# Earlier load of the segment keys into SBUF, and a partition-major DRAM layout for the per-edge maxima

A Trainium2 kernel in raw Bass, reviewed for correctness before it was run.

## The reference

~~~python
import numpy as np
import jax
import jax.numpy as jnp
def _softmax(x, axis=-1):
    return jax.nn.softmax(x, axis=axis)
def _gelu(x):
    return jax.nn.gelu(x, approximate=True)
def _silu(x):
    return jax.nn.silu(x)
def _sigmoid(x):
    return jax.nn.sigmoid(x)
def _layernorm(x, axis=-1, eps=1e-05):
    m = jnp.mean(x, axis=axis, keepdims=True)
    v = jnp.var(x, axis=axis, keepdims=True)
    return (x - m) / jnp.sqrt(v + eps)
def _scatter_add(tgt, idx, src, axis=0):
    return tgt.at[idx].add(src)
def _segment_sum(src, seg, n):
    return jax.ops.segment_sum(src, seg, n)
kernel_name = 'mk_gnn_preln_d2_gnn_r8_747c07'
def setup_inputs(seed: int=0):
    np.random.seed(seed)
    _w = jnp.asarray
    def _rec_inputs():
        import jax
        import jax.numpy as jnp
        _gk = jax.random.key(seed)
        x = -0.0005121 + 1.001 * jax.random.normal(jax.random.fold_in(_gk, 1), (12500, 64), jnp.float32)
        src = jax.random.randint(jax.random.fold_in(_gk, 2), (200000,), 0, 12500, jnp.int32)
        dst = jax.random.randint(jax.random.fold_in(_gk, 3), (200000,), 0, 12500, jnp.int32)
        _o = jnp.argsort(dst, stable=True)
        src = src[_o]
        dst = dst[_o]
        edge_attr_64 = 0.000102155 + 1.00015 * jax.random.normal(jax.random.fold_in(_gk, 11), (200000, 64), jnp.float32)
        return (x, src, dst, edge_attr_64)
    x, src, dst, edge_attr_64 = _rec_inputs()
    def _L0_gnn_setup():
        import jax, jax.numpy as jnp
        import numpy as np
        N, E, F, H, ED = (6250, 62500, 64, 4, 64)
        NEG_SLOPE = 0.2
        BN_EPS = 1e-05
        SM_EPS = 1e-16
        def gatv2_layer(x, edge_index, edge_attr, W_l, b_l, W_r, b_r, W_e, att, bias, gamma, beta):
            n = x.shape[0]
            x_l = (x @ W_l + b_l).reshape(n, H, F)
            x_r = (x @ W_r + b_r).reshape(n, H, F)
            src0, dst0 = (edge_index[0], edge_index[1])
            cnt = jax.ops.segment_sum(jnp.ones((edge_attr.shape[0],), x.dtype), dst0, num_segments=n)
            loop_attr = jax.ops.segment_sum(edge_attr, dst0, num_segments=n) / jnp.maximum(cnt, 1.0)[:, None]
            src = jnp.concatenate([src0, jnp.arange(n, dtype=src0.dtype)])
            dst = jnp.concatenate([dst0, jnp.arange(n, dtype=dst0.dtype)])
            ea = jnp.concatenate([edge_attr, loop_attr], axis=0)
            e_emb = (ea @ W_e).reshape(-1, H, F)
            m = jax.nn.leaky_relu(x_l[src] + x_r[dst] + e_emb, NEG_SLOPE)
            alpha = jnp.einsum('ehf,hf->eh', m, att)
            amax = jax.ops.segment_max(alpha, dst, num_segments=n)
            ex = jnp.exp(alpha - amax[dst])
            denom = jax.ops.segment_sum(ex, dst, num_segments=n)
            alpha = ex / (denom[dst] + SM_EPS)
            out = jax.ops.segment_sum(x_l[src] * alpha[..., None], dst, num_segments=n)
            out = out.mean(axis=1) + bias
            mu = out.mean(axis=0)
            var = out.var(axis=0)
            out = gamma * (out - mu) * jax.lax.rsqrt(var + BN_EPS) + beta
            return jax.nn.relu(out)
        key = jax.random.key(seed)
        ks = jax.random.split(key, 12)
        s = 1.0 / np.sqrt(F)
        se = 1.0 / np.sqrt(ED)
        return {'x': jax.random.normal(ks[0], (N, F), jnp.float32), 'edge_index': jax.random.randint(ks[1], (2, E), 0, N, jnp.int32), 'edge_attr': jax.random.normal(ks[2], (E, ED), jnp.float32), 'W_l': jax.random.normal(ks[3], (F, H * F), jnp.float32) * s, 'b_l': jnp.zeros((H * F,), jnp.float32), 'W_r': jax.random.normal(ks[4], (F, H * F), jnp.float32) * s, 'b_r': jnp.zeros((H * F,), jnp.float32), 'W_e': jax.random.normal(ks[5], (ED, H * F), jnp.float32) * se, 'att': jax.random.normal(ks[6], (H, F), jnp.float32) * s, 'bias': jnp.zeros((F,), jnp.float32), 'gamma': jnp.ones((F,), jnp.float32), 'beta': jnp.zeros((F,), jnp.float32)}
    _L0_gnn_all = _L0_gnn_setup()
    _L0_gnn_in = {k: v for k, v in _L0_gnn_all.items() if k in ('W_l', 'b_l', 'W_r', 'b_r', 'W_e', 'att', 'bias', 'gamma', 'beta')}
    del _L0_gnn_all
    def _L1_gnn_setup():
        import jax, jax.numpy as jnp
        import numpy as np
        N_NODES = 12500
        N_EDGES = 150000
        DIM_IN = 64
        DIM_OUT = 64
        key = jax.random.key(seed)
        k_x, k_e, k_wl, k_wr = jax.random.split(key, 4)
        x = jax.random.normal(k_x, (N_NODES, DIM_IN), dtype=jnp.float32)
        edge_index = jax.random.randint(k_e, (2, N_EDGES), 0, N_NODES, dtype=jnp.int64)
        scale = 1.0 / np.sqrt(DIM_IN)
        w_l = jax.random.uniform(k_wl, (DIM_OUT, DIM_IN), dtype=jnp.float32, minval=-scale, maxval=scale)
        w_r = jax.random.uniform(k_wr, (DIM_OUT, DIM_IN), dtype=jnp.float32, minval=-scale, maxval=scale)
        b = jnp.zeros((DIM_OUT,), dtype=jnp.float32)
        return {'x': x, 'edge_index': edge_index, 'w_l': w_l, 'w_r': w_r, 'b': b}
    _L1_gnn_all = _L1_gnn_setup()
    _L1_gnn_in = {k: v for k, v in _L1_gnn_all.items() if k in ('w_l', 'w_r', 'b')}
    del _L1_gnn_all
    return {'x': x, 'src': src, 'dst': dst, 'edge_attr_64': edge_attr_64, 'L0_gnn_W_l': _L0_gnn_in['W_l'], 'L0_gnn_b_l': _L0_gnn_in['b_l'], 'L0_gnn_W_r': _L0_gnn_in['W_r'], 'L0_gnn_b_r': _L0_gnn_in['b_r'], 'L0_gnn_W_e': _L0_gnn_in['W_e'], 'L0_gnn_att': _L0_gnn_in['att'], 'L0_gnn_bias': _L0_gnn_in['bias'], 'L0_gnn_gamma': _L0_gnn_in['gamma'], 'L0_gnn_beta': _L0_gnn_in['beta'], 'L1_gnn_w_l': _L1_gnn_in['w_l'], 'L1_gnn_w_r': _L1_gnn_in['w_r'], 'L1_gnn_b': _L1_gnn_in['b']}
def reference(x, src, dst, edge_attr_64, L0_gnn_W_l, L0_gnn_b_l, L0_gnn_W_r, L0_gnn_b_r, L0_gnn_W_e, L0_gnn_att, L0_gnn_bias, L0_gnn_gamma, L0_gnn_beta, L1_gnn_w_l, L1_gnn_w_r, L1_gnn_b):
    import jax
    import jax.numpy as jnp
    def _L0_gnn_ref(x, edge_index, edge_attr, W_l, b_l, W_r, b_r, W_e, att, bias, gamma, beta):
        import jax, jax.numpy as jnp
        import numpy as np
        N, E, F, H, ED = (6250, 62500, 64, 4, 64)
        NEG_SLOPE = 0.2
        BN_EPS = 1e-05
        SM_EPS = 1e-16
        def gatv2_layer(x, edge_index, edge_attr, W_l, b_l, W_r, b_r, W_e, att, bias, gamma, beta):
            n = x.shape[0]
            x_l = (x @ W_l + b_l).reshape(n, H, F)
            x_r = (x @ W_r + b_r).reshape(n, H, F)
            src0, dst0 = (edge_index[0], edge_index[1])
            cnt = jax.ops.segment_sum(jnp.ones((edge_attr.shape[0],), x.dtype), dst0, num_segments=n)
            loop_attr = jax.ops.segment_sum(edge_attr, dst0, num_segments=n) / jnp.maximum(cnt, 1.0)[:, None]
            src = jnp.concatenate([src0, jnp.arange(n, dtype=src0.dtype)])
            dst = jnp.concatenate([dst0, jnp.arange(n, dtype=dst0.dtype)])
            ea = jnp.concatenate([edge_attr, loop_attr], axis=0)
            e_emb = (ea @ W_e).reshape(-1, H, F)
            m = jax.nn.leaky_relu(x_l[src] + x_r[dst] + e_emb, NEG_SLOPE)
            alpha = jnp.einsum('ehf,hf->eh', m, att)
            amax = jax.ops.segment_max(alpha, dst, num_segments=n)
            ex = jnp.exp(alpha - amax[dst])
            denom = jax.ops.segment_sum(ex, dst, num_segments=n)
            alpha = ex / (denom[dst] + SM_EPS)
            out = jax.ops.segment_sum(x_l[src] * alpha[..., None], dst, num_segments=n)
            out = out.mean(axis=1) + bias
            mu = out.mean(axis=0)
            var = out.var(axis=0)
            out = gamma * (out - mu) * jax.lax.rsqrt(var + BN_EPS) + beta
            return jax.nn.relu(out)
        return gatv2_layer(x, edge_index, edge_attr, W_l, b_l, W_r, b_r, W_e, att, bias, gamma, beta)
    def _L1_gnn_ref(x, edge_index, w_l, w_r, b):
        import jax, jax.numpy as jnp
        import numpy as np
        N_NODES = 12500
        N_EDGES = 150000
        DIM_IN = 64
        DIM_OUT = 64
        src = edge_index[0]
        dst = edge_index[1]
        n = x.shape[0]
        msgs = x[src]
        summed = jax.ops.segment_sum(msgs, dst, num_segments=n)
        deg = jax.ops.segment_sum(jnp.ones((msgs.shape[0],), dtype=x.dtype), dst, num_segments=n)
        mean_aggr = summed / jnp.maximum(deg, 1.0)[:, None]
        out = mean_aggr @ w_l.T + x @ w_r.T + b
        return out
    edge_index = jnp.stack([src, dst])
    h = jnp.maximum(_layernorm(x, axis=-1), 0.0)
    x = x + _L0_gnn_ref(h, edge_index, edge_attr_64, L0_gnn_W_l, L0_gnn_b_l, L0_gnn_W_r, L0_gnn_b_r, L0_gnn_W_e, L0_gnn_att, L0_gnn_bias, L0_gnn_gamma, L0_gnn_beta)
    h = jnp.maximum(_layernorm(x, axis=-1), 0.0)
    x = x + _L1_gnn_ref(h, edge_index, L1_gnn_w_l, L1_gnn_w_r, L1_gnn_b)
    return x
_drawn_inputs = setup_inputs
def setup_inputs(seed=0):
    import zlib
    import numpy as np
    out = dict(_drawn_inputs(seed))
    spreads = {'L0_gnn_b_l': (0.0, 0.463),
     'L0_gnn_b_r': (0.0, 0.458),
     'L0_gnn_bias': (0.0, 0.8),
     'L0_gnn_gamma': (1.0, 0.2),
     'L0_gnn_beta': (0.0, 0.1),
     'L1_gnn_b': (0.0, 0.1)}
    factors = {}
    for name, (base, spread) in spreads.items():
        noise = np.random.default_rng([zlib.crc32(name.encode()), seed]).standard_normal(out[name].shape)
        drawn = base * np.exp(spread * noise) if base else spread * noise
        out[name] = jnp.asarray(drawn.astype(out[name].dtype))
    for name, factor in factors.items():
        out[name] = (out[name] * factor).astype(out[name].dtype)
    return out
~~~

## The kernel before

This version passed the check below.

Parts that the change does not touch are left out, as marked.

~~~python
import numpy as np
N, E, F, H = 12500, 200000, 64, 4
NB = 98
NP = NB * 128
NT = 1563
NS = 1664
G = 128
NIT = NS // G
NHALF = NS // 16
WC = 66
MC = H * WC
AC = 329
CH = NS * 128 // 32
BIGNEG = -1.0e30
def build(nc, x, src_t, dst_t, dfirst, ea, w_l, b_l, w_r, b_r, w_e, rep, bias, v_l, v_r, cst, trow, out):
    import concourse.bass as bass
    from concourse import mybir
    f32, bf16, i32 = mybir.dt.float32, mybir.dt.bfloat16, mybir.dt.int32
    ALU, ACT, AX = mybir.AluOpType, mybir.ActivationFunctionType, mybir.AxisListType
    ds = bass.ds
    V, A, P, Q, S = nc.vector, nc.scalar, nc.tensor, nc.gpsimd, nc.sync
    def sb(name, shape, dt=f32):
        return nc.alloc_sbuf_tensor(name, shape, dt).ap()
    def dram(name, shape, dt=f32):
        return nc.dram_tensor(name, shape, dt, kind="Internal").ap()
    BIG = sb("BIG", [128, 26000 + NS * 4])
    AL = sb("AL", [128, NS * 4])
    LM = BIG[:, 26000:26000 + NS * 4]
    X0, SCR = BIG[:, 0:NB * F], BIG[:, NB * F:2 * NB * F]
    def tab(k):
        return BIG[:, 12560 + k * NS:12560 + (k + 1) * NS]
    X = AL[:, 0:NB * F]
    C = sb("C", [128, 128 + 128 + 13 + 2])
    ident, iota, sidx, padm = C[:, 0:128], C[:, 128:256], C[:, 256:269], C[:, 269:270]
    pidx = C[:, 270:271]
    Wz = sb("Wz", [128, MC])
    Wzs = sb("Wzs", [128, MC])
    Wr = sb("Wr", [128, 2, MC])
    Wb = BIG[0:1, 32070:32070 + 2 * MC].rearrange("p (t c) -> p t c", c=MC)
    a8 = sb("a8", [128, MC])
    REP = sb("REP", [128, 256 + 192])
    W2 = sb("W2", [128, F])
    Wl2 = sb("Wl2", [128, 2, F])
    allone = sb("allone", [128, 128])
    ones = allone[0:1, :]
    zall = sb("zall", [128, 16, 2, F])
    zo = sb("zo", [128, 2, 256])
    tmp = sb("tmp", [128, MC])
    oh = sb("oh", [128, 4, 4, 128])
    mS = sb("mS", [128, 4, 16], i32)
    mR = sb("mR", [128, 4, 16])
    alq = sb("alq", [128, 2, 64])
    lmS = sb("lmS", [128, 4, 64])
    sm = sb("sm", [128, 17, NB])
    bT = sm.rearrange("p k b -> p (k b)")[0:1, 0:NS].bitcast(i32)
    sc2 = sb("sc2", [128, 3])
    rc = sb("rc", [128, NB])
    rb = sb("rb", [128, 12, AC])
    rbf_ = rb.rearrange("p s c -> p (s c)")
    rB = rbf_[:, 0:2048].bitcast(bf16).rearrange("p (h s e) -> p h s e", h=2, e=128)
    ohT = rbf_[:, 2048:3072].rearrange("p (q s n) -> p q s n", q=2, n=128)
    hw = rbf_[:, 0:2048].rearrange("p (g h f) -> p g h f", h=4, f=F)
    PS = nc.alloc_psum_tensor("PS", [128, 8, 512], f32).ap()
    hD = dram("hD", [NP, F])
    h2D = dram("h2D", [NP, F])
    keyD = dram("keyD", [1, NS * 128 + 2])
    metaS = dram("metaS", [NHALF + 2, 128, 16], i32)
    metaR = dram("metaR", [NHALF + 2, 128, 16])
    relD = dram("relD", [NHALF + 1, 16 * 128], bf16)
    tabD = dram("tabD", [3, NS], i32)
    zD = dram("zD", [NS // 4, 128, 8 * F])
    lmD = dram("lmD", [NHALF + 2, 128, 64])
    class Tick:
        def __init__(self, name):
            self.s, self.n = nc.alloc_semaphore(name), 0
        def on(self, ins, k=1):
            ins.then_inc(self.s, k)
            self.n += k
            return ins
        def wait(self, *engines):
            for e in engines:
                e.wait_ge(self.s, self.n)
    class Flow:
        def __init__(self, name):
            self.s, self.n, self.eng = nc.alloc_semaphore(name), 0, None
        def take(self, eng, k=1):
            assert self.eng in (None, eng)
            self.eng = eng
            self.n += k
            eng.wait_ge(self.s, self.n)
        def close(self):
            if self.n:
                self.eng.wait_ge(self.s, self.n).then_inc(self.s, -self.n)
            self.n, self.eng = 0, None
    def take1(eng, sem):
        eng.wait_ge(sem, 1).then_inc(sem, -1)
    def close(*flows):
        for f in flows:
            f.close()
    sv, sa, sp, sg = Tick("sv"), Tick("sa"), Tick("sp"), Tick("sg")
    nsem = [0]
    def dsem():
        nsem[0] += 1
        return Tick(f"d{nsem[0]}")
    def dma(eng, o, i, t):
        t.on(eng.dma_start(o, i), 16)
    def v(ins):
        sv.on(ins)
        sv.wait(V)
    def barrier():
        nc.all_engine_barrier()
    def bc(ap, shape):
        return ap.to_broadcast(shape)
    dW, dC, dX, dT = dsem(), dsem(), dsem(), dsem()
    X03, X3 = (t.rearrange("p (b f) -> p b f", f=F) for t in (X0, X))
    dF = tab(7)[0:1, 0:NT].bitcast(i32)
    dma(A, dF, dfirst, dT)
    TR = tab(8)[0:1, 0:NT]
    dma(S, TR, trow, dT)
    dma(A, C, cst, dC)
    dT.wait(S)
    dma(S, X03, x.rearrange("(b p) f -> p b f", p=128), dX)
    def by_head(t, rows):
        return t[rows, :].rearrange("p (h c) -> p h c", c=WC)
    Wz4 = by_head(Wz, slice(0, 128))
    Wr4 = Wr.rearrange("p t (h c) -> p t h c", c=WC)
    a84 = by_head(a8, slice(0, 128))
    Wb4 = Wb.rearrange("p t (h c) -> p t h c", c=WC)
    dma(S, REP, rep, dW)
    dma(S, Wz4[0:64, :, 0:F], w_l.rearrange("k (h f) -> k h f", f=F), dW)
    dma(S, Wz4[64:128, :, 0:F], w_e.rearrange("k (h f) -> k h f", f=F), dW)
    sg.on(Q.memset(Wr, 0.0))
    sg.wait(S)
    for t in range(2):
        dma(S, Wr4[64 * t:64 * t + 64, t, :, 0:F], w_r.rearrange("k (h f) -> k h f", f=F), dW)
    dma(S, Wb4[:, 0, :, 0:F], b_l.rearrange("(o h f) -> o h f", o=1, f=F), dW)
    dma(S, Wb4[:, 1, :, 0:F], b_r.rearrange("(o h f) -> o h f", o=1, f=F), dW)
    dma(S, W2[0:64, :], v_l, dW)
    dma(S, W2[64:128, :], v_r, dW)
    for h in range(H):
        dma(S, Wl2[(h % 2) * 64:(h % 2) * 64 + 64, h // 2, :], w_l[:, h * F:(h + 1) * F], dW)
    sg.on(Q.memset(allone, 1.0))
    ONE = tab(1)[:, 0:NT]
    sg.on(Q.memset(ONE, 1.0))
    sg.on(Q.memset(a84[:, :, 64:65], 1.0))
    sg.on(Q.memset(a84[:, :, 65:66], -1.0))
    pad = zall[0:1, 0, 0, 0:1]
    sg.on(Q.memset(pad, -5.0))
    dK = dsem()
    sg.wait(S)
    dma(S, keyD[:, 0:1], pad, dK)
    dma(S, keyD[:, NS * 128 + 1:NS * 128 + 2], pad, dK)
    TB, CMP = tab(0), tab(6)[:, 0:NT]
    dT.wait(V)
# ... lines 155 to 183 left out
    sv.wait(Q, S)
    dG, dB = dsem(), dsem()
    dI = tab(2).bitcast(i32).rearrange("p (k e) -> p k e", e=128)
    sI = tab(3).bitcast(i32).rearrange("p (k e) -> p k e", e=128)
    for k in range(13):
        for o, t in ((dI, dst_t), (sI, src_t)):
            dG.on(Q.indirect_dma_start(o[:, k, :], None, t,
                                       bass.IndirectOffsetOnAxis(tI[:, 0, k:k + 1], 0)), 16)
    with nc.allow_non_contiguous_dma(reason="two small tables, once"):
        for r in range(2):
# ... lines 194 to 220 left out
            dma(S, to[:, b], hout[:, b], t)
    dX.wait(V)
    H0 = AL[:, 0:NB * F]
    H03 = H0.rearrange("p (b f) -> p b f", f=F)
    dH = dsem()
    layernorm_relu(X03, H03, SCR.rearrange("p (b f) -> p b f", f=F), 8, hD, dH)
    dG.wait(V)
    RELf, SF, DFf, V1, V2 = tab(4), tab(5), tab(6), tab(7), tab(8)
    REL, DF = (t.rearrange("p (k e) -> p k e", e=128) for t in (RELf, DFf))
    v(V.tensor_copy(SF, tab(3).bitcast(i32)))
    v(V.tensor_copy(DFf, tab(2).bitcast(i32)))
    for k in range(13):
        sv.on(V.tensor_scalar(REL[:, k, :], DF[:, k, :], b128[:, k:k + 1], None, ALU.subtract))
    sv.wait(V, P)
    RB = BIG[:, 31200:31200 + NS // 2].bitcast(bf16)
    v(V.tensor_copy(RB, RELf))
    sv.wait(S)
    tI3, slot, past = sb("tI3", [128, 13], i32), sm[:, 6, 0:13], sm[:, 7, 0:13]
    v(V.tensor_scalar(tI3, tI[:, 0, :], 127, None, ALU.bitwise_and))
    v(V.tensor_copy(slot, tI3))
    v(V.tensor_scalar(past, slot, float(NB), float(NB * AC - F), ALU.is_ge, ALU.mult))
    v(V.scalar_tensor_tensor(slot, slot, float(AC), past, ALU.mult, ALU.subtract))
    v(V.tensor_copy(tI3, slot))
    sv.wait(S)
    with nc.allow_non_contiguous_dma(reason="a small table, once"):
        dma(S, tabD[2, :].rearrange("(k p) -> p k", p=128), tI3, dB)
    dM = dsem()
    dma(S, relD[0:NHALF].rearrange("(k a) (b e) -> (a b) k e", a=8, e=128), RB.rearrange("p (k e) -> p k e", e=128), dM)
    dma(S, relD[NHALF:NHALF + 1].rearrange("a (b e) -> (a b) e", e=128), RB[0:16, 0:128], dM)
    v(V.tensor_scalar(V1, RELf, 0.0, None, ALU.is_ge))
    v(V.scalar_tensor_tensor(V2, RELf, 127.0, V1, ALU.is_le, ALU.mult))
    v(V.scalar_tensor_tensor(V1, DFf, 1.0, V2, ALU.add, ALU.mult))
    v(V.tensor_scalar(V2, V1, -1.0, None, ALU.add))
    sv.wait(S)
    dma(S, keyD[:, 1:1 + NS * 128].rearrange("o (k p e) -> (o p) k e", p=128, e=128),
        V2.rearrange("p (k e) -> p k e", e=128), dK)
    MR, MS = tab(9), tab(10).bitcast(i32)
    for which, frm, to in ((0, RELf, MR), (1, SF, MS)):
        for k in range(13):
            bk = which * 4 + k // 4
            sp.on(P.transpose(PS[:, bk, (k % 4) * 128:(k % 4) * 128 + 128], frm[:, k * 128:k * 128 + 128], ident))
        sp.wait(V)
        for q in range(4):
            w = min(512, NS - 512 * q)
            sv.on(V.tensor_copy(to[:, 512 * q:512 * q + w], PS[:, which * 4 + q, 0:w]))
    sv.wait(S)
    MR3 = MR.rearrange("p (a c) -> p a c", c=16)
    dma(S, metaR[0:NHALF].rearrange("a p c -> p a c"), MR3, dM)
    dma(S, metaR[NHALF:NHALF + 2].rearrange("a p c -> p a c"), MR3[:, 0:2, :], dM)
    MS3 = MS.rearrange("p (a c) -> p a c", c=16)
    dma(S, metaS[0:NHALF].rearrange("a p c -> p a c"), MS3, dM)
    dma(S, metaS[NHALF:NHALF + 2].rearrange("a p c -> p a c"), MS3[:, 0:2, :], dM)
    dW.wait(V, P)
    sg.wait(V)
    lin = sm[:, 5, 0:4]
    prod = tmp[:, 0:256].rearrange("p (h f) -> p h f", f=F)
    attv = REP[:, 0:256].rearrange("p (h f) -> p h f", f=F)
    def extend(w4, n):
        v(V.tensor_tensor(prod[n], w4[:, :, 0:F], attv[n], ALU.mult))
        v(V.tensor_reduce(lin[n], prod[n], AX.X, ALU.add))
        v(V.tensor_scalar(w4[:, :, 64], lin[n], 0.2, None, ALU.mult))
        v(V.tensor_scalar(w4[:, :, 65], lin[n], -0.2, None, ALU.mult))
    v(V.tensor_scalar(a84[:, :, 0:F], attv, 0.8, None, ALU.mult))
    v(V.tensor_tensor(Wb4[:, 0, :, 0:F], Wb4[:, 0, :, 0:F], Wb4[:, 1, :, 0:F], ALU.add))
    extend(Wz4, slice(0, 128))
    for t in range(2):
        extend(Wr4[64 * t:64 * t + 64, t], slice(64 * t, 64 * t + 64))
    extend(Wb4[:, 0, :, :], slice(0, 1))
    v(V.tensor_copy(Wzs, Wz))
    v(V.tensor_tensor(Wzs[0:64, :], Wzs[0:64, :], Wr[0:64, 0, :], ALU.add))
    v(V.tensor_scalar(Wl2, Wl2, 0.25, None, ALU.mult))
    sv.wait(S)
    dB.wait(S)
    dma(S, bT, tabD[0:1, :], dB)
    barrier()
    sp.on(P.matmul(PS[:, 0, 0:MC], ones, Wb[:, 0, :], start=True, stop=True))
    sp.wait(V)
    v(V.tensor_copy(tmp, PS[:, 0, 0:MC]))
    sv.wait(P)
    z4 = zo.rearrange("p t (u c) -> p (t u) c", c=128)
    at = {}
    for p in range(NB // 2 + 1):
        if p < NB // 2:
            if p >= 2:
                P.wait_ge(sa.s, at["copy", p - 2])
            sp.on(P.transpose(PS[:, p % 2, 0:128], H0[:, 128 * p:128 * p + 128], ident))
            if p >= 4:
                A.wait_ge(sp.s, at["mul", 2 * p - 7])
            sp.wait(A)
            sa.on(A.copy(z4[:, p % 4, :], PS[:, p % 2, 0:128]))
            at["copy", p] = sa.n
        if p >= 1:
            p -= 1
            P.wait_ge(sa.s, at["copy", p])
            for b in (2 * p, 2 * p + 1):
                if b >= 6:
                    P.wait_ge(sv.s, at["out", b - 6])
                m = PS[:, 2 + b % 6, 0:MC]
                sp.on(P.matmul(m, z4[:, p % 4, :], Wr[:, b % 2, :], start=True, stop=True))
                at["mul", b] = sp.n
                sp.wait(V)
                sv.on(V.tensor_tensor(BIG[:, b * MC:(b + 1) * MC], m, tmp, ALU.add))
                at["out", b] = sv.n
    dB.wait(S, V, P)
    dM.wait(S)
    dK.wait(S)
    dH.wait(S, Q)
    barrier()
    def sems(name, n):
        return [nc.alloc_semaphore(f"{name}{i}") for i in range(n)]
    def flows(name, n):
        return [Flow(f"{name}{i}") for i in range(n)]
    NQ = G // 4
    hs = sems("hs", 8)
    assert [q.num for q in hs] == list(range(hs[0].num, hs[0].num + 8))
    es, st, ms, mr, mb, mf = flows("es", 4), flows("st", 4), flows("ms", 4), flows("mr", 4), flows("mb", 2), flows("mf", 2)
    gf, t_rdy, zo_rdy, oh_rdy, m_rdy, dv_done, go, fin = flows("p1_", 8)
    Q.inc_swdge_sem(hs, [64] * 8, mode="add")
    for q in st:
        S.sem_inc(q.s, 16)
    S.sem_inc(mf[1].s, 1)
    S.sem_inc(dv_done.s, 4)
    def load_src(row, slot):
        S.dma_start(mS[:, slot, :], metaS[row, :, :].rearrange("a p c -> (a p) c")).then_inc(ms[slot].s, 16)
    msf = Flow("msf")
    S.sem_inc(msf.s, 2)
    for half in range(2):
        load_src(ds(half, 1), half)
    barrier()
    def load_rel_turned(row, p):
        S.dma_start(rB[:, p, :, :].rearrange("p s e -> p (s e)"),
                    relD[row, :].rearrange("a c -> (a c)").partition_broadcast(128)).then_inc(mb[p].s, 16)
    class Table:
        made = {}
        def __init__(self, eng, tab, i, name, top):
            self.eng, self.tab, self.i, self.top = eng, tab, i, top
            if name not in self.made:
                self.made[name] = [eng.alloc_register(f"{name}{j}") for j in range(16)]
            self.regs = self.made[name]
        def __call__(self, j):
            if j % 16 == 0:
                self.eng.load(self.regs, self.tab[0:1, ds(self.i * G + j, 16)])
            return self.eng.snap(self.regs[j % 16], min_val=0, max_val=self.top)
    def ahead(eng, ap):
        eng.lower_ap(ap)
        return ap
    def load_rel(row, slot):
        S.dma_start(mR[:, slot, :], metaR[row, :, :].rearrange("a p c -> (a p) c")).then_inc(mr[slot].s, 16)
    def onehots(q):
        if q % 4 == 0:
            mrv.take(V)
        k = q % 4
        return V.tensor_tensor(oh[:, q % 4, :, :], bc(iota.unsqueeze(1), [128, 4, 128]),
                               bc(mR[:, (q // 4) % 4, 4 * k:4 * k + 4].unsqueeze(2), [128, 4, 128]), ALU.is_equal)
    def onehot(eng, q, k):
        j = 4 * (q % 4) + k
        return eng.tensor_scalar(oh[:, q % 4, k, :], iota, mR[:, (q // 4) % 4, j:j + 1], None, ALU.is_equal)
    def onehots_turned(q):
        p = (q // 4) % 2
        if q % 4 == 0:
            mb[p].take(V, 16)
        k = q % 4
        return V.tensor_scalar(ohT[:, q % 2, :, :], rB[:, p, 4 * k:4 * k + 4, :], pidx, None, ALU.is_equal)
    load_rel_turned(ds(0, 1), 0)
    D, dD = BIG[:, 25998:25998 + CH + 2], dsem()
    kf = keyD[0, :]
    for h in range(4):
        dma(S, D[h:128:4, :], bass.AP(kf.tensor, 0, [[CH, 32], [1, CH + 2]]), dD)
    for q in range(2):
        onehots_turned(q).then_inc(oh_rdy.s, 1)
    close(mb[0])
    with nc.Fori(0, NIT) as i:
        et = Table(S, tabD[1:2, :], i, "e", NT * 128 - 128)
        for j in range(G):
            if j % 16 == 12:
                half = j // 16
                msf.take(S)
                load_src(ds(i * (G // 16) + half + 2, 1), (half + 2) % 4)
                mf[(half + 1) % 2].take(S)
                load_rel_turned(ds(i * (G // 16) + half + 1, 1), (half + 1) % 2)
            if j % 4 == 0:
                st[(j // 4) % 4].take(S, 16)
                S.sem_inc(gf.s, 1)
            S.dma_start(zall[:, j % 16, 1, :], ea[ds(et(j), 128), :]).then_inc(es[(j // 4) % 4].s, 16)
        for j in range(G):
            q = j // 4
            if j % 16 == 0:
                Q.inc_swdge_sem(hs[q % 8:q % 8 + 4], [64] * 4, mode="sub")
                Q.sem_inc(go.s, 1)
                ms[(j // 16) % 4].take(Q, 16)
            if j % 4 == 0:
                gf.take(Q)
            Q.indirect_dma_start(zall[:, j % 16, 0, :], None, hD,
                                 bass.IndirectOffsetOnAxis(mS[:, (j // 16) % 4, j % 16:j % 16 + 1], 0)
                                 ).then_inc(hs[q % 8], 16)
        pt = Table(P, bT, i, "pb", NB - 1)
        def turn(p):
            for j in (2 * p, 2 * p + 1):
                if j % 16 == 0:
                    take1(P, go.s)
                if j % 4 == 0:
                    P.wait_ge(hs[(j // 4) % 8], 64)
                    es[(j // 4) % 4].take(P, 64)
                ins = P.transpose(PS[:, p % 2, (j % 2) * 128:(j % 2) * 128 + 128],
                                  zall[:, j % 16, :, :].rearrange("p t f -> p (t f)"), ident)
            ins.then_inc(t_rdy.s, 1)
        def products(j):
            xr = ahead(P, BIG[:, ds(pt(j) * MC, MC)])
            if j % 4 == 0:
                oh_rdy.take(P)
            dv_done.take(P)
            if j % 2 == 0:
                zo_rdy.take(P)
            m = PS[:, 2 + j % 4, 0:MC]
            P.matmul(m, zo[:, (j // 2) % 2, (j % 2) * 128:(j % 2) * 128 + 128], Wz, start=True, stop=False)
            P.matmul(m, ohT[:, (j // 4) % 2, j % 4, :], xr, start=False, stop=True).then_inc(m_rdy.s, 1)
        turn(0)
        for p in range(G // 2):
            if p + 1 < G // 2:
                turn(p + 1)
            products(2 * p)
            products(2 * p + 1)
        for p in range(G // 2):
            t_rdy.take(A)
            A.copy(zo[:, p % 2, :], PS[:, p % 2, 0:256]).then_inc(zo_rdy.s, 1)
            if p % 2 == 1:
                q = p // 2
                A.dma_start(zD[ds(i * NQ + q, 1), :, :].rearrange("a p c -> (a p) c"),
                            zall[:, 4 * (q % 4):4 * (q % 4) + 4, :, :].rearrange("p s t f -> p (s t f)")
                            ).then_inc(st[q % 4].s, 16)
        def keep_alpha(half):
            V.tensor_copy(AL[:, ds(i * (4 * G) + 64 * half, 64)], alq[:, half % 2, :])
        for j in range(G):
            m_rdy.take(V)
            if j % 4 == 3:
                onehots_turned(j // 4 + 2).then_inc(oh_rdy.s, 1)
            if j % 16 == 12:
                V.sem_inc(mf[(j // 16) % 2].s, 1)
            if j % 16 == 9 and j > 16:
                keep_alpha(j // 16 - 1)
            for h in range(H):
                m = PS[:, 2 + j % 4, h * WC:(h + 1) * WC]
                k = V.scalar_tensor_tensor(m, m, 0.0, a84[:, h, :], ALU.max, ALU.mult,
                                           accum_out=alq[:, (j // 16) % 2, 4 * (j % 16) + h:4 * (j % 16) + h + 1])
            k.then_inc(dv_done.s, 1)
            if j % 16 == 15:
# ... lines 467 to 470 left out
        close(*es, *st, *ms, *mb, *mf, msf, gf, t_rdy, zo_rdy, oh_rdy, m_rdy, dv_done, fin)
    barrier()
    for q in st + ms[0:2]:
        S.wait_ge(q.s, 16)
    stored = nc.alloc_semaphore("stored")
    S.sem_inc(stored, 1)
    Fl, AT = BIG[:, 6660:6660 + CH + 1], BIG[:, 13320:13320 + CH]
    AL4 = AL.rearrange("p (j c h) -> p c j h", c=52, h=4)
    CP = BIG[:, 0:CH]
    v(V.tensor_copy(CP.rearrange("p (c j h) -> p c j h", j=32, h=4), AL4))
    sv.wait(P)
    def move(q, o, i):
        if q % 2:
            sa.on(A.copy(o, i))
        else:
            sv.on(V.tensor_copy(o, i))
    marks = []
    for q in range(13):
        if q >= 4:
            sv_n, sa_n = marks[q - 4]
            P.wait_ge(sv.s, sv_n)
            P.wait_ge(sa.s, sa_n)
        for r in range(4):
            sp.on(P.transpose(PS[:, q % 4, r * 128:r * 128 + 128], CP[:, (4 * q + r) * 128:(4 * q + r) * 128 + 128], ident))
        sp.wait(A if q % 2 else V)
        move(q, AT[:, q * 512:q * 512 + 512], PS[:, q % 4, :])
        marks.append((sv.n, sa.n))
    dD.wait(V)
    V.wait_ge(stored, 1)
    v(V.tensor_tensor(Fl, D[:, 1:CH + 2], D[:, 0:CH + 1], ALU.not_equal))
    v(V.tensor_scalar(Fl, Fl, BIGNEG, None, ALU.mult))
    sa.wait(V)
    B = D[:, 0:CH]
    ini = sc2[:, 0:1]
    row = zall.rearrange("p s a f -> p (s a f)")
    eR, fR, cR = row[0:1, 0:128], row[0:1, 128:256], row[0:1, 256:384]
    def segmented_max(out, data, flags, backwards):
        def d(ap):
            return ap[:, ::-1] if backwards else ap
        last = out[:, 0:1] if backwards else out[:, CH - 1:CH]
        keep = sc2[:, 1:3]
        v(V.tensor_copy(keep[:, 1:2], flags[:, 0:1]))
        v(V.tensor_reduce(keep[:, 1:2], flags, AX.X, ALU.min))
        v(V.tensor_tensor_scan(d(out), d(flags), d(data), BIGNEG, ALU.add, ALU.max))
        v(V.tensor_copy(keep[:, 0:1], last))
        sv.wait(P)
        for c in range(2):
            sp.on(P.matmul(PS[0:1, 4, c * 128:c * 128 + 128], keep[:, c:c + 1], ident, start=True, stop=True))
        sp.wait(V)
        v(V.tensor_copy(row[0:1, 0:256], PS[0:1, 4, 0:256]))
        v(V.memset(cR, BIGNEG))
        e3, f3, c3 = (t.rearrange("p (j h) -> p h j", h=4) for t in (eR, fR, cR))
        for h in range(4):
            if backwards:
                o, a, b = c3[:, h, 0:31][:, ::-1], f3[:, h, 1:32][:, ::-1], e3[:, h, 1:32][:, ::-1]
            else:
                o, a, b = c3[:, h, 1:32], f3[:, h, 0:31], e3[:, h, 0:31]
            v(V.tensor_tensor_scan(o, a, b, BIGNEG, ALU.add, ALU.max))
        sv.wait(P)
        sp.on(P.matmul(PS[:, 5, 0:1], cR, ones[0:1, 0:1], start=True, stop=True))
        sp.wait(V)
        v(V.tensor_copy(ini, PS[:, 5, 0:1]))
        v(V.tensor_tensor_scan(d(out), d(flags), d(data), ini, ALU.add, ALU.max))
    FWD = AL
    segmented_max(FWD, AT, Fl[:, 0:CH], False)
    segmented_max(B, FWD, Fl[:, 1:CH + 1], True)
    v(V.tensor_tensor(AT, AT, B, ALU.subtract))
    sv.wait(A)
    sa.on(A.activation(AT, AT, ACT.Exp))
    ex_rdy = sa.n
    v(V.scalar_tensor_tensor(FWD, Fl[:, 1:CH + 1], 0.0, B, ALU.is_lt, ALU.mult))
    sv.wait(P, Q)
    sg.on(Q.memset(BIG[:, 0:13320], 0.0))
    sg.on(Q.memset(BIG[:, 20000:26000], 0.0))
    sg.on(Q.memset(rb[:, :, 264:265], 1.0))
    marks = []
    dL = dsem()
    LM4 = LM.rearrange("p (j c h) -> p c j h", c=52, h=4)
    LM3 = LM.rearrange("p (a c) -> p a c", c=64)
    for q in range(26):
        frm, to = (FWD, LM4) if q < 13 else (AT, AL4)
        k = q % 13
        if q == 13:
            P.wait_ge(sa.s, ex_rdy)
            sv.wait(S)
            sa.wait(S)
            dma(S, lmD[0:NHALF].rearrange("a p c -> p a c"), LM3, dL)
            dma(S, lmD[NHALF:NHALF + 2].rearrange("a p c -> p a c"), LM3[:, 0:2, :], dL)
        if q >= 4:
            sv_n, sa_n = marks[q - 4]
            P.wait_ge(sv.s, sv_n)
            P.wait_ge(sa.s, sa_n)
        for r in range(4):
            c = 4 * k + r
            sp.on(P.transpose(PS[:, q % 4, r * 128:r * 128 + 128], frm[:, c * 128:c * 128 + 128], ident))
        sp.wait(A if q % 2 else V)
        move(q, to[:, 4 * k:4 * k + 4, :, :], PS[:, q % 4, :].rearrange("p (c j h) -> p c j h", c=4, h=4))
        marks.append((sv.n, sa.n))
    sv.wait(P, V)
    sa.wait(V)
    sp.wait(V)
    v(V.memset(BIG[:, 13320:20000], 0.0))
    dL.wait(Q, S)
    sg.on(Q.memset(BIG[:, 26000:32300], 0.0))
    sg.wait(P)
    hb = zall.rearrange("p (q s) t f -> p q s t f", s=4)
    hq, ml = flows("hq", 4), flows("ml", 4)
    o2_rdy, hx, hz, x_rdy, px_rdy, ag_rdy, rbf, hbf, c2_acc, lm_st, mrf, mrv, mrq = flows("p2_", 13)
    def load_maxima(row, slot):
        S.dma_start(lmS[:, slot, :], lmD[row, :, :].rearrange("a p c -> (a p) c")).then_inc(ml[slot].s, 16)
    S.sem_inc(mrf.s, 2)
    for half in range(2):
        load_rel(ds(half, 1), half)
        load_maxima(ds(half, 1), half)
        mr[half].take(S, 16)
    S.sem_inc(mrv.s, 2)
    S.sem_inc(mrq.s, 2)
    S.sem_inc(hbf.s, 4)
    S.sem_inc(rbf.s, 3)
    S.sem_inc(c2_acc.s, 1)
    close(*mr[0:2])
    barrier()
    mrv.take(V)
    for q in range(2):
        for k in range(1, 4):
            onehot(V, q, k).then_inc(o2_rdy.s, 1)
    close(mrv)
    with nc.Fori(0, NIT) as i:
        for q in range(NQ):
            half, k = q // 4, q % 4
            ahead2, slot = ds(i * (G // 16) + half + 2, 1), (half + 2) % 4
            if k == 1:
                mrf.take(S)
                load_rel(ahead2, slot)
                load_maxima(ahead2, slot)
            if k == 3:
                mr[slot].take(S, 16)
                S.sem_inc(mrv.s, 1)
                S.sem_inc(mrq.s, 1)
            hbf.take(S)
            S.dma_start(hb[:, q % 4, :, :, :].rearrange("p s t f -> p (s t f)"),
                        zD[ds(i * NQ + q, 1), :, :].rearrange("a p c -> (a p) c")).then_inc(hq[q % 4].s, 16)
        for q in range(NQ):
            k = q % 4
            alq4 = ahead(A, AL[:, ds(i * (4 * G) + 16 * q, 16)].rearrange("p (s h) -> p s h", h=4))
            rbf.take(A, {0: 2, 2: 0}.get(q, 1))
            r = rb[:, 4 * (q % 3):4 * (q % 3) + 4, :]
            A.copy(r[:, :, 256:260], alq4).then_inc(hx.s, 1)
            if k == 0:
                ml[(q // 4) % 4].take(A, 16)
            A.copy(r[:, :, 260:264], lmS[:, (q // 4) % 4, 16 * k:16 * k + 16].rearrange("p (s h) -> p s h", h=4)
                   ).then_inc(lm_st.s, 1)
            hq[k].take(A, 16)
            A.copy(r[:, :, 265:329], hb[:, k, :, 1, :]).then_inc(hz.s, 1)
            lm_st.take(A)
            for n in range(4):
                ins = A.activation(r[:, n, 192:256], hb[:, k, n, 0, :], ACT.Copy, scale=r[:, n, 259:260])
            ins.then_inc(x_rdy.s, 1)
        for q in range(NQ):
            if q % 4 == 0:
                mrq.take(Q)
            hx.take(Q)
            onehot(Q, q, 0)
            hz.take(Q)
            r = rb[:, 4 * (q % 3):4 * (q % 3) + 4, :]
            Q.tensor_tensor(r[:, :, 0:192].rearrange("p s (h f) -> p s h f", f=F),
                            bc(hb[:, q % 4, :, 0, :].unsqueeze(2), [128, 4, 3, F]),
                            bc(r[:, :, 256:259].unsqueeze(3), [128, 4, 3, F]), ALU.mult).then_inc(px_rdy.s, 1)
        for j in range(G):
            if j % 4 == 0:
                x_rdy.take(P)
                px_rdy.take(P)
            if j % 4 != 1:
                o2_rdy.take(P)
            P.matmul(PS[:, j % 8, 0:AC], oh[:, (j // 4) % 4, j % 4, :], rb[:, 4 * ((j // 4) % 3) + j % 4, :],
                     start=True, stop=True).then_inc(ag_rdy.s, 1)
        vt = Table(V, bT, i, "wb", NB - 1)
        for j in range(G):
            a = ahead(V, BIG[:, ds(vt(j) * AC, AC)])
            if j % 4 == 3:
                ag_rdy.take(V)
                V.sem_inc(rbf.s, 1)
                V.sem_inc(hbf.s, 1)
                c2_acc.take(V)
            else:
                c2_acc.take(V)
                ag_rdy.take(V)
            V.tensor_tensor(a, a, PS[:, j % 8, 0:AC], ALU.add).then_inc(c2_acc.s, 1)
            if j % 16 == 9:
                mrv.take(V)
            if j % 4 > 0:
                onehot(V, j // 4 + 2, j % 4).then_inc(o2_rdy.s, 1)
            if j % 16 == 15:
                V.sem_inc(mrf.s, 1)
        close(*hq, *ml, *mr, mrf, mrv, mrq, hz, o2_rdy, hx, x_rdy, px_rdy, ag_rdy, rbf, hbf, c2_acc, lm_st)
    for half in range(2):
        S.wait_ge(ml[half].s, 16)
    S.sem_inc(mrv.s, 1)
    barrier()
    ACC = BIG[:, 0:NB * AC].rearrange("p (b c) -> p b c", c=AC)
    es3 = ACC[:, :, 265:329]
    den, Mx, ct = ACC[:, :, 256:260], ACC[:, :, 260:264], ACC[:, :, 264]
    SM = sm
    ac1 = SM[:, 1, :]
    def sm4(k):
        return SM[:, k:k + 4, :].rearrange("p k b -> p (k b)").rearrange("p (b h) -> p b h", h=4)
    as4, w4 = sm4(2), sm4(6)
    v(V.tensor_scalar(rc, ct, 1.0, None, ALU.max))
    v(V.reciprocal(rc, rc))
    v(V.tensor_scalar(ac1, ct, 1.0, -1.0, ALU.min, ALU.add))
    v(V.tensor_scalar(ac1, ac1, -BIGNEG, None, ALU.mult))
    v(V.tensor_tensor(Mx, Mx, bc(ac1.unsqueeze(2), [128, NB, 4]), ALU.add))
    GB = 7
    NG = NB // GB
    zg = AL[:, 0:2 * GB * 128].rearrange("p (t g c) -> p t g c", t=2, c=128)
    hDv = hD.rearrange("(b p) f -> p b f", p=128)
    dZ = [dsem(), dsem()]
    at = {}
    def self_loop_inputs(g):
# ... lines 690 to 697 left out
    w53 = w5.rearrange("p (b c) -> p b c", c=5)
    dWb = dsem()
    sg.on(Q.memset(Wbd, 0.0))
    sg.wait(S)
    for u in range(GB):
        dma(S, Wbd[5 * u:5 * u + 4, u * F:(u + 1) * F], b_l.rearrange("(h f) -> h f", f=F), dWb)
        dma(S, Wbd[5 * u + 4:5 * u + 5, u * F:(u + 1) * F], bias.rearrange("(o f) -> o f", o=1), dWb)
    dI2, oh_flat = dsem(), oh.rearrange("p q s n -> p (q s n)")
    sI2 = oh_flat[:, 0:NS].bitcast(i32)
    dma(S, sI2.rearrange("p (k e) -> p k e", e=128), src_t.rearrange("(k p) e -> p k e", p=128), dI2)
# ... lines 708 to 878 left out
    v(V.scalar_tensor_tensor(X3, YC3, 0.0, X3, ALU.max, ALU.add))
    dH2 = dsem()
    layernorm_relu(X3, H23, SQ3, 8, h2D, dH2)
    dma(S, bT, tabD[0:1, :], dB)
# ... lines 883 to 896 left out
    def pass3(i, gathers):
        for half in range(G // 16):
            mrf.take(S)
            load_rel(ds(i * (G // 16) + half + 2, 1), (half + 2) % 4)
            mr[(half + 2) % 4].take(S, 16)
            S.sem_inc(mrv.s, 1)
        for half in range(0, (gathers + 15) // 16):
            s3f.take(A)
            A.copy(mS[:, half % 4, :], sT[:, ds(i * G + 16 * half, 16)]).then_inc(s3_rdy.s, 1)
        for j in range(gathers):
            q = j // 4
# ... lines 908 to 913 left out
            Q.indirect_dma_start(ACC[:, j % NB, j // NB * F:j // NB * F + F], None, h2D,
                                 bass.IndirectOffsetOnAxis(mS[:, (j // 16) % 4, j % 16:j % 16 + 1], 0)
                                 ).then_inc(g1[q % 16], 16)
        pt = Table(P, tabD[2:3, :], i, "sl", NB * AC - F)
        for j in range(G):
            rows = ahead(P, BIG[:, ds(pt(j), F)])
            if j < gathers:
                if j % 16 == 0:
# ... lines 922 to 929 left out
        for j in range(G):
            if j % 4 == 0 and j // 4 + 1 < NQ:
                onehots(j // 4 + 1).then_inc(o3_rdy.s, 1)
            a = ahead(V, BIG[:, 192:192 + NB * AC][:, ds(vt(j) * AC, F)])
            c3_acc.take(V)
            a3_rdy.take(V)
# ... lines 936 to 948 left out
    at = {}
    dO = dsem()
    outv = out.rearrange("(b p) f -> p b f", p=128)
    for b in range(NB + 1):
# ... lines 953 to 975 left out
def kernel(**inputs):
# ... lines 977 to 982 left out
    arrays = {
# ... lines 984 to 990 left out
        "rep": np.tile(np.concatenate([a["L0_gnn_att"].reshape(-1), a["L0_gnn_gamma"], a["L0_gnn_beta"],
# ... lines 992 to 996 left out
    arrays["cst"] = np.concatenate([np.eye(128), np.tile(p[None, :], (128, 1)), p[:, None] + 128 * np.arange(13)[None, :],
# ... lines 998 to 1001 left out
    aps = [nc.dram_tensor(k, t.shape, mybir.dt.from_np(t.dtype), kind="ExternalInput").ap() for k, t in arrays.items()]
    out = nc.dram_tensor("out", (NP, F), mybir.dt.float32, kind="ExternalOutput").ap()
# ... lines 1004 to 1007 left out
~~~

## The change

The segment keys are read back from `keyD` into `D` before the node-table products, so this 3.4 MB transfer overlaps the transposes and matmuls instead of competing with the first edge loop. The waits on `dM` and `dK` move up with it, because `D` reuses the columns those stores read from. `lmD` becomes `[128, (NHALF + 2) * 64]`, so the maxima are stored as one long run per partition rather than many 256-byte pieces. `load_maxima` then fetches a 64-column window at a computed offset.

~~~diff
--- before.py
+++ after.py
@@ -68,9 +68,9 @@
     metaR = dram("metaR", [NHALF + 2, 128, 16])
     relD = dram("relD", [NHALF + 1, 16 * 128], bf16)
     tabD = dram("tabD", [3, NS], i32)
     zD = dram("zD", [NS // 4, 128, 8 * F])
-    lmD = dram("lmD", [NHALF + 2, 128, 64])
+    lmD = dram("lmD", [128, (NHALF + 2) * 64])
     class Tick:
         def __init__(self, name):
             self.s, self.n = nc.alloc_semaphore(name), 0
         def on(self, ins, k=1):
@@ -295,9 +295,15 @@
     barrier()
     sp.on(P.matmul(PS[:, 0, 0:MC], ones, Wb[:, 0, :], start=True, stop=True))
     sp.wait(V)
     v(V.tensor_copy(tmp, PS[:, 0, 0:MC]))
-    sv.wait(P)
+    sv.wait(P, S)
+    dM.wait(S)
+    dK.wait(S)
+    D, dD = BIG[:, 25998:25998 + CH + 2], dsem()
+    kf = keyD[0, :]
+    for h in range(4):
+        dma(S, D[h:128:4, :], bass.AP(kf.tensor, 0, [[CH, 32], [1, CH + 2]]), dD)
     z4 = zo.rearrange("p t (u c) -> p (t u) c", c=128)
     at = {}
     for p in range(NB // 2 + 1):
         if p < NB // 2:
@@ -321,10 +327,8 @@
                 sp.wait(V)
                 sv.on(V.tensor_tensor(BIG[:, b * MC:(b + 1) * MC], m, tmp, ALU.add))
                 at["out", b] = sv.n
     dB.wait(S, V, P)
-    dM.wait(S)
-    dK.wait(S)
     dH.wait(S, Q)
     barrier()
     def sems(name, n):
         return [nc.alloc_semaphore(f"{name}{i}") for i in range(n)]
@@ -381,12 +385,8 @@
             mb[p].take(V, 16)
         k = q % 4
         return V.tensor_scalar(ohT[:, q % 2, :, :], rB[:, p, 4 * k:4 * k + 4, :], pidx, None, ALU.is_equal)
     load_rel_turned(ds(0, 1), 0)
-    D, dD = BIG[:, 25998:25998 + CH + 2], dsem()
-    kf = keyD[0, :]
-    for h in range(4):
-        dma(S, D[h:128:4, :], bass.AP(kf.tensor, 0, [[CH, 32], [1, CH + 2]]), dD)
     for q in range(2):
         onehots_turned(q).then_inc(oh_rdy.s, 1)
     close(mb[0])
     with nc.Fori(0, NIT) as i:
@@ -545,18 +545,17 @@
     sg.on(Q.memset(rb[:, :, 264:265], 1.0))
     marks = []
     dL = dsem()
     LM4 = LM.rearrange("p (j c h) -> p c j h", c=52, h=4)
-    LM3 = LM.rearrange("p (a c) -> p a c", c=64)
     for q in range(26):
         frm, to = (FWD, LM4) if q < 13 else (AT, AL4)
         k = q % 13
         if q == 13:
             P.wait_ge(sa.s, ex_rdy)
             sv.wait(S)
             sa.wait(S)
-            dma(S, lmD[0:NHALF].rearrange("a p c -> p a c"), LM3, dL)
-            dma(S, lmD[NHALF:NHALF + 2].rearrange("a p c -> p a c"), LM3[:, 0:2, :], dL)
+            dma(S, lmD[:, 0:NHALF * 64], LM, dL)
+            dma(S, lmD[:, NHALF * 64:(NHALF + 2) * 64], LM[:, 0:128], dL)
         if q >= 4:
             sv_n, sa_n = marks[q - 4]
             P.wait_ge(sv.s, sv_n)
             P.wait_ge(sa.s, sa_n)
@@ -575,14 +574,14 @@
     sg.wait(P)
     hb = zall.rearrange("p (q s) t f -> p q s t f", s=4)
     hq, ml = flows("hq", 4), flows("ml", 4)
     o2_rdy, hx, hz, x_rdy, px_rdy, ag_rdy, rbf, hbf, c2_acc, lm_st, mrf, mrv, mrq = flows("p2_", 13)
-    def load_maxima(row, slot):
-        S.dma_start(lmS[:, slot, :], lmD[row, :, :].rearrange("a p c -> (a p) c")).then_inc(ml[slot].s, 16)
+    def load_maxima(at, slot):
+        S.dma_start(lmS[:, slot, :], lmD[:, ds(at, 64)]).then_inc(ml[slot].s, 16)
     S.sem_inc(mrf.s, 2)
     for half in range(2):
         load_rel(ds(half, 1), half)
-        load_maxima(ds(half, 1), half)
+        load_maxima(half * 64, half)
         mr[half].take(S, 16)
     S.sem_inc(mrv.s, 2)
     S.sem_inc(mrq.s, 2)
     S.sem_inc(hbf.s, 4)
@@ -601,9 +600,9 @@
             ahead2, slot = ds(i * (G // 16) + half + 2, 1), (half + 2) % 4
             if k == 1:
                 mrf.take(S)
                 load_rel(ahead2, slot)
-                load_maxima(ahead2, slot)
+                load_maxima((i * (G // 16) + half + 2) * 64, slot)
             if k == 3:
                 mr[slot].take(S, 16)
                 S.sem_inc(mrv.s, 1)
                 S.sem_inc(mrq.s, 1)
~~~

## The check

The check is the build for the chip, then a run in the instruction-level simulator with its race detector on. The run must end, and the outputs must be finite and agree with the reference within bounds. The ways it can end:

A. it passes
B. a data race: two accesses to the same memory (SBUF, PSUM or DRAM) that nothing orders, a PSUM bank conflict among them
C. a semaphore race: a wait that different increments can meet, or an increment or clear that is not ordered with a wait and can change what the wait sees
D. deadlock or hang: instructions wait on each other for ever, whether the build finds the cycle, the simulator stops, or the run times out
E. NaN or inf turns up in an output or on the way
F. wrong values: finite, but they differ from the reference by more than the check allows
G. a read of memory that was never written or still holds another tile's data, or an access out of bounds
H. the build refuses the kernel: no space, an operand or instruction that the hardware rules do not allow, or a check of the builder such as low-precision accumulation
I. the chip stops the program with an error

## The review, before the run

**Early load of `D` (most at risk).** CH is 1664·128/32 = 6656, so `D` covers BIG columns 25998 to 32656, exactly the end of BIG. Earlier users of those columns:
- `V2` = tab(8), 25872–27536, is read by the `keyD` store on `dK`.
- `MR` = tab(9) and `MS` = tab(10), 27536–30864, are read by the meta stores on `dM`.
- `RB`, 31200–32032, is read by the two `relD` stores on `dM`.
- `Wb`, 32070–32598 on partition 0, is read by the bias matmul.

The new code places `dM.wait(S)` and `dK.wait(S)` ahead of the four DMAs. No later DMA joins either semaphore, so the waits are for the full counts: six DMAs (96) on `dM` and three (48) on `dK`. `dK` also covers the key store and both pad cells, so `keyD` is complete before it is read.

`Wb` is the subtle one, because its matmul is issued just above. V waits on `sp` before copying PSUM to `tmp`, `v` counts that copy on `sv`, and the line is now `sv.wait(P, S)`. S therefore follows the matmul through V. Without the added S this would be a race.

**What runs beside the load.** The node-table loop writes `BIG[:, b * MC:(b + 1) * MC]`. Its last column is 98·264 = 25872, below 25998. It also reads `H0` in AL and uses `zo`, `tmp`, `Wr` and PSUM, none of which lies in `D`. `load_src` and `load_rel_turned` write `mS` and `rB`, outside BIG. The first Fori loop reads at most BIG column 25872, and the old version already had `D` in flight there. The first consumer still runs `dD.wait(V)` for 4·16 = 64.

**Waits removed after the loop.** S has already passed `dM` and `dK` when it reaches the later `barrier()`. Readers of `metaS`, `metaR` and `relD` keep the same order. `dB` and `dH` are still waited there. The moved waits on `dM` and `dK` are only for stores S issued itself, and the P/A/V loop needs nothing from S, so no cycle appears.

**Semaphore allocation.** `dD` is now allocated before `hs`. This shifts the `hs` numbers by one but keeps them consecutive, which is what the assert demands. The total is unchanged.

**`lmD` layout.** NHALF is 104, so a row has 106·64 = 6784 columns. The first store fills columns 0–6656 from all of `LM`. The second fills 6656–6784 from `LM[:, 0:128]`, the same data as the old `LM3[:, 0:2, :]`. Old `lmD[a, p, c]` is new `lmD[p, 64a + c]`, and the load takes columns 64a to 64a+64, so `lmS` receives the same values.

The largest dynamic start is (12·8 + 7 + 2)·64 = 6720, and its window ends at 6784, exactly in bounds. Every column has been written. The prologue uses 0 and 64.

The order is unchanged. S waits `sv` and `sa` before the stores, and `dL.wait(Q, S)` precedes both the memset of columns 26000–32300 and the first `load_maxima`. Slot reuse in `lmS` and the counts on `ml` are untouched.

**Operand rules.** The window has a contiguous inner run of 256 bytes and 128 rows on both sides, so it needs no non-contiguous permission. A store row is 26,624 bytes, about the size of a `D` row that already worked. The offset is an affine loop expression times a constant. Indexing `metaR` by `ahead2` already needs such a product.

**Numerics.** No arithmetic changed. No PSUM bank or accumulation flag is touched.

The place deserving the least trust is the reuse of `Wb` and the meta columns by `D`. The two DMA waits and the extra S in `sv.wait(P, S)` close it. The dynamic slice in the second dimension of a DRAM tensor is next, as a builder question only.

A 0.91, B 0.03, C 0.005, D 0.005, E 0.005, F 0.015, G 0.01, H 0.015, I 0.005

Forecast: A

## The result

The version passed the check.

## Which parts matter

Each of these was run through the same check:

- the change without its part at lines 385 to 388 (from `D, dD = BIG[:, 25998:25998 + CH + 2], dsem()`) of the kernel before: failed with a data race ("RaceCondition: Single-core race (core 0) / WRITE(BIG) without proper synchronization with prior op WRITE(BIG) that updates d10 to 16, but this WRITE only waited on d10 >= 0. Both are SDMA packets (numbered per (queue, engine) ring, over the whole run, in the order their producers registered them): prior is packets on HWDGE queue of SP (qSPDynamicHW) engines 0,1,2,3,4,5,6,7,8,9,10,11,12,13,14,15 (#30 on engine 0); current is packets on HWDGE queue of SP (qSPDynamicHW) engines 0,1,2,3,4,5,6,7,8,9,10,11,12,13,14,15 (#37 on engine 0): same ring (engine 0), b")
- the change without its part at lines 579 to 580 (from `def load_maxima(row, slot):`) of the kernel before: was refused by the build ("IndexError: too many indices for AP: access pattern is 2-dimensional, but 3 were indexed /   line 1003, in kernel: build(nc, *aps, out) /   line 583, in build: load_maxima(half * 64, half)")

## Why

The change moves a DMA over reused columns and re-lays one DRAM tensor. Both hold.

**`D` over the earlier tables.** CH is 6656, so `D` is columns 25998 to 32656 of `BIG`. Inside that range lie `V2` (25872–27536, in part), `MR` and `MS` (27536–30864), `RB` (31200–32032) and `Wb` (32070–32598, partition 0).

The key store reads `V2` and is counted on `dK`. The meta and `relD` stores read `MR`, `MS` and `RB` and are counted on `dM`. `dM.wait(S)` and `dK.wait(S)` now stand before the four loads, for 6·16 = 96 and, in the lines printed, 3·16 = 48. No DMA between these waits and their old place joins either semaphore. `dK` also orders the read of `keyD` after all three writes to it. Leaving these waits at their old place would let the load overwrite store sources in flight, and read `keyD` before its write had landed (not run).

**`Wb` and the added S.** The matmul that reads `Wb` comes after `barrier()`, so the barrier does not cover it. V waits for it with `sp.wait(V)`, copies PSUM to `tmp` through `v`, and S waits for that copy in `sv.wait(P, S)`. With `sv.wait(P)` alone, S could start the load while the PE still reads `Wb` (not run).

**The loop beside the load.** Its `BIG` writes end at 98·264 = 25872, below 25998. Its inputs are in `AL`, `C`, `zo`, `Wr`, `tmp` and PSUM.

**The old load had to go.** The run that kept lines 385 to 388 failed with a race: "WRITE(BIG) without proper synchronization with prior op WRITE(BIG) that updates d10 to 16, but this WRITE only waited on d10 >= 0". Counting the `dsem()` calls printed above, the new `dD` is the tenth. The second set of loads writes the same bytes under another semaphore, and nothing waits for the first. The `barrier()` calls between them do not complete these SP loads. The message names the same SP ring for both packets, so the detector does not take a shared ring as an order between these two writes. That agrees with the Trainium skill, "DMA: Bandwidth & Descriptors", which makes the completion semaphore the order between dependent DMAs.

**`lmD`.** The old element `[a, p, c]` is now `[p, 64a + c]`. The two stores fill columns 0–6656 and 6656–6784, so every column is written. The last dynamic start is (12·8 + 7 + 2)·64 = 6720, and its window ends at 6784. `dL.wait(Q, S)` still precedes every load.

The declaration, stores, load and call sites must change together. Keeping the old `load_maxima` was refused with "IndexError: too many indices for AP". A slip that kept the number of dimensions, such as leaving out the `* 64` in the offset, would not meet that refusal (not run).

**What is not settled.** No run removed the added S or the moved waits, so their need rests on the code. No timing is shown.

## On a chip

The simulator pass says nothing of whether the early load hides its time, or how the 256-byte runs, now at a pitch of 27,136 bytes in `lmD`, compare with the old contiguous 32 KiB blocks; no chip run or timing is shown. The order of the loads after the stores rests on full completion counts, which the Trainium skill's "DMA: Bandwidth & Descriptors" gives as the point at which all data has landed.

## The review in hindsight

The forecast was right. The deciding step was to list the last readers of columns 25998–32656 and tie each to a wait, above all the bias matmul (`TR`, an earlier tenant of `tab(8)`, is not listed, but `V2` is written over it): "S therefore follows the matmul through V. Without the added S this would be a race." The barrier before that matmul could easily have been taken as cover, and the review did not take it so.

The bounds of the `lmD` window were worked out to the last trip, 6720 to 6784, which closed the out-of-bounds suspicion.

One small gap remains. The review treated the move as an insertion with its waits and did not say that deleting the old four loads is itself needed for ordering. The run that kept them raced on `BIG`.

## What to carry to other kernels

When a DMA is moved earlier into reused memory, list every earlier user of those bytes by column range, and tie each to a wait on the issuing engine, including instructions issued after the last barrier. Check also that nothing between the new place and the old one touches those bytes or writes the source. Make sure the old copy of the transfer is gone: two SP loads of the same bytes with no wait between them that shows the first complete are a race even on one queue, and a barrier between them does not complete the first. When a DRAM layout changes, follow the declaration, stores, loads and offsets together; here the build caught a wrong number of indices, which says nothing of a wrong offset.
